# A change to a kernel

A Trainium2 kernel in raw Bass. Each change is traced through the code before it is run; then its result is given, and at the end why.

## The inputs

From the reference program:

~~~python
kernel_name = 'mk_vit_tower_cls_d1_tok_img256_r4_d1f86f'
~~~

The reference program's inputs, by name, type and shape:

~~~text
x: float32 [64, 64, 64, 1]
cls_tok: float32 [1, 1, 64]
L0_tok_p_w: float32 [3, 32]
L0_tok_p_b: float32 [32]
L0_tok_fw1: float32 [4, 32, 32, 12, 12, 2]
L0_tok_fw2: float32 [4, 32, 32, 12, 12, 2]
L0_tok_w_w: float32 [4, 32, 32]
L0_tok_w_b: float32 [4, 32]
L0_tok_bn_g: float32 [4, 32]
L0_tok_bn_b: float32 [4, 32]
L0_tok_q_w: float32 [32, 1]
L0_tok_q_b: float32 [1]
L0_attn_kln_weight: float32 [8, 1, 8]
L0_attn_kln_bias: float32 [8, 1, 8]
L0_attn_vln_weight: float32 [8, 1, 8]
L0_attn_vln_bias: float32 [8, 1, 8]
L0_ffn_router_w: float32 [8, 64]
L0_ffn_w1: float32 [8, 64, 64]
L0_ffn_b1: float32 [8, 64]
L0_ffn_w2: float32 [8, 64, 64]
L0_ffn_b2: float32 [8, 64]
~~~

## The kernel

This version passes the check below. Parts that the changes do not touch are left out, as marked.

~~~python
import numpy as np
import concourse.bass as bass
from concourse import mybir
from contextlib import ExitStack
BATCH, SIDE, CHANNELS, LAYERS = 64, 64, 32, 4
KX_HALF, KY = 12, 12
KX = 2 * KX_HALF
KYH = KY // 2
POSITIONS = SIDE * SIDE
SAMPLES = BATCH * POSITIONS
QUAD = 4
QUADS = BATCH // QUAD
FEATURE_ROWS = 3
FEATURED = 28
PASSES = LAYERS - 1
# ... lines 16 to 18 left out
DIM = HEADS * HEAD_DIM
# ... lines 20 to 31 left out
    for half in range(2):
# ... lines 33 to 37 left out
    for half in range(2):
# ... lines 39 to 65 left out
def shape_tables():
# ... lines 67 to 71 left out
    average = (p[:, None] % 32 == p[None, :] % 32).astype(np.float32) / QUAD
# ... lines 73 to 88 left out
def tower_kernel(nc, images, p_rows, p_cols, mode_w, conv_w, conv_t, layer_cols, q_cols, cls_tok, head_rows,
# ... lines 90 to 104 left out
    with ctx:
        def sem(name):
            return ctx.enter_context(nc.semaphore(name))
        def sems(name, n=2):
            return [sem(f"{name}{i}") for i in range(n)]
# ... lines 110 to 114 left out
        ps = ctx.enter_context(nc.psum_tensor("ps", [128, 8, 512], fp32))
        view = lambda at, n: arena[:, at:at + n]
        A_MODES = 0
        A_RING = A_MODES + BATCH * KY * KX_HALF
        A_OUT = A_RING + HELD * 768
        A_P = A_OUT + 2 * POSITIONS
        A_G = A_P + POSITIONS
# ... lines 122 to 125 left out
        half = lambda tile, h: tile[:, 2048 * h:2048 * h + 2048]
# ... lines 127 to 141 left out
        part = view(A_OUT + POSITIONS, 48 * CHANNELS).rearrange("p (k c) -> p k c", c=CHANNELS)
# ... lines 143 to 153 left out
        stream = [*buf_b, *buf_a, view(A_MODES, POSITIONS), view(A_MODES + POSITIONS, POSITIONS), view(A_P, POSITIONS)]
# ... lines 155 to 166 left out
        ident, average, image_of = masks[:, 0:128], masks[:, 128:256], masks[:, 256:288]
# ... lines 168 to 180 left out
        energy = take(3 * KY + 2)
        sums_oo, sums_ox = energy[:, 0:KY], energy[:, KY:3 * KY]
        lone_energy, other_energy = energy[:, 3 * KY:3 * KY + 1], energy[:, 3 * KY + 1:3 * KY + 2]
        energy_w, weighed = take(3 * KY + 2), take(3 * KY + 2)
# ... lines 185 to 188 left out
        cols2, pair_sums = take(2), take(2)
        (x2_sum, m_sum, w01, zero_sum, r1, r2, r3, mean, var, root, inv, t2, t4, qp, q4, qbias, eps_col,
# ... lines 191 to 194 left out
        expconv = take(FEATURED * CHANNELS)
        mode_q = take(32)
        hrows = take(256)
# ... lines 198 to 204 stand in the diff
        layer_in = sem("layer_in")
        tables_in, late_in, zeroed, grids_in = sem("tables_in"), sem("late_in"), sem("zeroed"), sem("grids_in")
        img_turned, part_full, spect_full = sem("img_turned"), sem("part_full"), sem("spect_full")
# ... lines 208 to 210 left out
        spread_full_0, spread_ev_0 = sem("first_full"), sems("first_ev")
        first_st = sem("first_st")
        feats_zero, f_in = sem("feats_zero"), sems("f_in", FEATS)
        modes_st, last_st, late_st = sems("modes_st"), sem("last_st"), sem("late_st")
        w_in, signed = sems("w_in", KY), sem("signed")
        mix_full, mix_ev, mix_sq = sem("mix_full"), sem("mix_ev"), sem("mix_sq")
# ... lines 217 to 223 stand in the diff
        ld = [sems("ld_a"), sems("ld_b")]
        g_in, g_first = sems("g_in", 3), sems("g_first")
        map_st = sems("map_st")
        turn_done = sem("turn_done")
        a_full, a_free = sems("a_full"), sems("a_free")
# ... lines 229 to 235 left out
        kl_in, xl_full, xl_ev, xl_st, gl_in = sem("kl_in"), sem("xl_full"), sem("xl_ev"), sem("xl_st"), sems("gl_in")
        stream_in, fin_full = sems("stream_in", 7), sem("fin_full")
        bank_full, bank_ev, line_st = sem("bank_full"), sem("bank_ev"), sems("line_st")
# ... lines 239 to 244 left out
        top[0] = A_P
# ... lines 246 to 253 left out
        assert top[0] <= A_P
        h1, n2 = kk, vk
        outt = view(A_P + 4 * COLS, 2048 + 128)
# ... lines 257 to 280 left out
        job_full = sems("job_full")
        job_ev = sems("job_ev")
# ... lines 283 to 289 left out
        stored = sem("stored")
# ... lines 291 to 296 left out
        tok_st = sems("tok_st", len(GROUPS))
# ... lines 298 to 302 left out
        def wait_full(eng, k):
            eng.wait_ge(job_full[k % 2], k // 2 + 1)
        def wait_evacuated(eng, k):
            eng.wait_ge(job_ev[k % 2], k // 2 + 1)
# ... lines 307 to 331 left out
        def sync_tokens(sp):
            o = as_slots(dev)
            for i in range(2):
                sp.wait_ge(out_ready, i + 1)
                for e in range(2):
                    sp.dma_start(out[32 * i + e:32 * i + 32:2, 1:TOKENS, :].rearrange("s t d -> t s d"),
                                 o[64 * e:64 * e + 64, 16 * i:16 * i + 16, :]).then_inc(stored, 16)
            sp.wait_ge(out_ready, 3)
            sp.dma_start(out[:, 0, :], o[0:BATCH, BATCH // 2, :]).then_inc(stored, 16)
            sp.wait_ge(stored, 80)
# ... lines 342 to 353 left out
        def scalar_tokens(act):
            def evac(k, dst, rows, width):
                wait_full(act, k)
                src = ps[0:rows, bank(k):bank(k) + 4, :].rearrange("p b n -> p (b n)")[:, 0:width]
# ... lines 358 to 376 left out
            def gelu(p):
                for i, (at, n) in enumerate(PARTS[0:2]):
                    k = J_UP + 2 * p + i
                    wait_full(act, k)
                    src = ps[:, bank(k):bank(k) + 4, :].rearrange("p b n -> p (b n)")[:, 0:n]
# ... lines 382 to 397 left out
        def tensor_tokens(pe):
# ... lines 399 to 402 left out
            def turn(k, tiles, source, rows):
# ... lines 404 to 601 left out
        def vector_chain(dve, links):
            def link(ins):
                links[0] += 1
                ins.then_inc(vchain, 1)
                dve.wait_ge(vchain, links[0])
# ... lines 607 to 614 left out
            def masked(k, at):
                wait_full(dve, k)
                src = ps[:, bank(k):bank(k) + 2, :].rearrange("p b (i d) -> p (b i) d", d=DIM)
# ... lines 618 to 645 left out
            def rest(i):
                k, (at, n) = (J_N2T, J_N2T2, J_N2C)[i], PARTS[i]
                dve.wait_ge(n2_high, i + 1)
                src = ps[64:128, bank(k):bank(k) + 4, :].rearrange("p b n -> p (b n)")[:, 0:n]
# ... lines 650 to 655 left out
            for whole, high, low in ((w1, w1h, w1l), (router, rth, rtl)):
                nc.vector.tensor_copy(high, whole).then_inc(parted, 1)
                dve.wait_ge(parted, 1 if whole is w1 else 3)
                nc.vector.tensor_tensor(low, whole, high.bitcast(fp32), ALU.subtract).then_inc(parted, 1)
# ... lines 660 to 725 left out
            for p in range(EXPERTS // 2):
                for j, (at, n) in enumerate(SPREAD):
# ... lines 728 to 730 left out
                    src = ps[:, b:b + 2, :].rearrange("p b n -> p (b n)")[:, 0:n]
# ... lines 732 to 781 left out
        def mode_of(l, u):
            return KY * l + u
        GROUPED = 4 * KYH
        def group_of(l, n):
            return GROUPED * l + n
        def first_half(l):
            return ORDER[l][0] // 8
        LAST_SIX = ((KYH - 1, 0), (KYH - 1, 1), (KYH - 2, 2), (KYH - 2, 3), (KYH - 1, 2), (KYH - 1, 3))
        def place_of(n):
            return divmod(n, 4) if n < GROUPED - 6 else LAST_SIX[n - (GROUPED - 6)]
        def turn_of(p, r):
            return GROUPED - 6 + LAST_SIX.index((p, r)) if (p, r) in LAST_SIX else 4 * p + r
# ... lines 794 to 797 left out
        def mix_order(l):
            groups = list(range(GROUPED)) if l < PASSES else []
            steps = []
            for u in range(KY):
                for turn in range(2):
# ... lines 803 to 829 stand in the diff
            return (256 * (2 * l + 2), (512 + 16 * POOLS) * l + 256)[batch % 2]
        def per_map(l):
            return 128 if l < PASSES - 1 else 32
        def stores(l, n):
            return sum(MOVED * per_map(i) for i in range(l)) + n * per_map(l)
# ... lines 835 to 854 stand in the diff
                                  both[64 * t:64 * t + 64, e, 8 * j:8 * j + 8]).then_inc(stored, 16)
        def first_tile(eng, l, p):
            for n in range(2):
                wait_group(eng, l, turn_of(p, n))
            q = ORDER[l][0]
            for t in range(2):
                for e in range(2):
# ... lines 862 to 867 stand in the diff
            shared = batch == LAST and a > 0
            n = 0
            for t in range(2):
                for j in range(2):
                    for r in range(2):
                        for m in range(2):
                            n += 1
                            if shared and n not in (range(3, 17, 3), range(1, 17, 3), range(2, 17, 3))[part]:
                                continue
                            q = min(ORDER[l][4 * batch + a:4 * batch + a + n_quads])
                            src = stage[batch % 2][64 * t + 32 * j:64 * t + 32 * j + 32, q % 4:q % 4 + n_quads]\
# ... lines 879 to 881 left out
                            eng.dma_start(dst, src).then_inc((modes_st[batch % 2], last_st, late_st)[part], 16)
        def last_tile(eng, t):
            for r in range(4):
                eng.dma_start(g_last[64 * t + r:64 * t + 4 * KY:4], line_d[:, t, r]).then_inc(gl_in[t], 16)
        def spectra_placed(eng, l):
            if l == 0:
                eng.wait_ge(modes_st[0], 256)
                eng.wait_ge(first_st, 256)
            else:
                for s in range(2):
                    eng.wait_ge(modes_st[s], (256 * (1 + 2 * l), (512 + 16 * POOLS) * l)[s])
                eng.wait_ge(last_st, 16 * SPS * l)
                eng.wait_ge(late_st, 16 * ACTS * l)
        block = ctx.enter_context(nc.Block())
        @block.sync
        def _(sp):
            for dst, src in ((img[0:BATCH, :], images), (fy.rearrange("p h n -> p (h n)"), fy_d), (fx, fx_d),
                             (masks, masks_d), (p0, p_rows[0:1, :].broadcast_to([128, 32]))):
                sp.dma_start(dst, src).then_inc(tables_in, 16)
            for j in range(QUAD):
# ... lines 902 to 907 left out
            for u in range(FEATS):
                n = min(FEATURED, BATCH - FEATURED * u)
                for r in range(4):
                    quarter = slice(1024 * r, 1024 * r + 1024)
# ... lines 912 to 917 left out
            for j in range(QUAD):
                for r in range(2):
                    for m in range(2):
                        at = 144 * (2 * r + m)
                        dst = modes_run[64 * m + 32 * r:64 * m + 32 * r + 32, 32:64]\
                            .rearrange("p (q j) t n -> p j q (t n)", j=QUAD)[:, j]
                        sp.dma_start(dst, first_stage[1][32 * j:32 * j + 32, :, at:at + 144]).then_inc(first_st, 16)
            def map_store(l, i, h):
                dst = maps_d[l, ORDER[l][i], :, 2048 * h:2048 * h + 2048]
                if l < PASSES - 1:
                    blocks = dst.rearrange("(g c) (j n) -> j c g n", g=4, j=QUAD)
                    for j in range(QUAD):
                        src = half(h_out(l, i), h)[32 * j:32 * j + 32].rearrange("c (g n) -> c g n", g=4)
                        sp.dma_start(blocks[j], src).then_inc(map_st[i % 2], 16)
                else:
                    sp.dma_start(dst, half(h_out(l, i), h)).then_inc(map_st[i % 2], 16)
            def input_load(l, i, h):
                sp.dma_start(half(h_in(l, i), h), maps_d[l - 1, ORDER[l][i], :, 2048 * h:2048 * h + 2048])\
                  .then_inc(ld[i % 2][h], 16)
            def g_load(l, i):
                q = ORDER[l][i]
                for t in range(2):
                    sp.dma_start(gtile[i % 3][64 * t:64 * t + 4 * KY],
                                 half_d[t, q].rearrange("y r g n -> (y r) g n"))\
                      .then_inc(g_in[i % 3], 16)
            def mix(l):
                for p in range(KYH - 2):
                    store_inverse(sp, l, p, 0)
# ... lines 946 to 965 stand in the diff
                            sp.wait_ge(a_free[pair], set_of(l, "out", i, h) + 1)
                        sp.wait_ge(clipped, quad_of(l, i) + 1)
# ... lines 968 to 972 left out
            for l in range(PASSES):
# ... lines 974 to 977 left out
            def stream_load(k):
                sp.dma_start(stream[slot(k)], maps_d[PASSES - 1, CONSUMED[k]]).then_inc(stream_in[slot(k)], 16)
            for s in range(2):
                sp.wait_ge(map_st[s], stores(PASSES, 0))
            for pair in range(2):
                sp.wait_ge(a_full[pair], PER_PASS * PASSES)
            stream_load(2)
            stream_load(3)
            sp.wait_ge(x2_ev, mode_of(LAYERS - 1, 6) + 1)
            stream_load(4)
            sp.wait_ge(x2_full, mode_of(LAYERS - 1, KY - 1) + 1)
# ... lines 989 to 1004 left out
        def _(pool):
# ... lines 1006 to 1015 left out
            for l in range(LAYERS):
                for j in range(QUAD):
                    pool.dma_start(wbd[l][32 * j:32 * j + 32, 32 * j:32 * j + 32], conv_w[l]).then_inc(layer_in, 16)
                if l == 0:
                    for dst, src in ((fyt.rearrange("p h n -> p (h n)"), fyt_d),
                                     (fx2.rearrange("p r n -> p (r n)"), fx2_d), (ix, ix_d), (iy, iy_d),
                                     (qcols, q_cols)):
                        pool.dma_start(dst, src).then_inc(layer_in, 16)
                pool.dma_start(lcols[l], layer_cols[l]).then_inc(layer_in, 16)
            for j in range(QUAD):
# ... lines 1026 to 1032 left out
            for j in range(QUAD):
                for r in range(2):
                    for m in range(2):
                        at = 144 * (2 * r + m)
                        dst = modes_run[64 * m + 32 * r:64 * m + 32 * r + 32, 0:32]\
                            .rearrange("p (q j) t n -> p j q (t n)", j=QUAD)[:, j]
# ... lines 1039 to 1042 left out
            def place(l, batch):
                parts = ((0, 2), (2, 2)) if batch == LAST else ((0, 4),)
                for a, n_quads in parts:
# ... lines 1046 to 1051 stand in the diff
                for ky in range(HELD, KY):
                    weights(l, ky)
                if l < PASSES:
                    pool.wait_ge(mix_full, mode_of(l, 0) + 1)
                    pool.wait_ge(signed, 2 * (KY * l + HELD))
# ... lines 1057 to 1059 left out
                    pool.wait_ge(pads_zero, 2 * l + 2)
                for ky in range(HELD, KY):
                    negate(l, ky)
# ... lines 1063 to 1068 stand in the diff
                    for ky in range(HELD):
                        weights(l + 1, ky)
                    for ky in range(HELD):
# ... lines 1072 to 1104 left out
        def _(act):
# ... lines 1106 to 1110 left out
            for h in range(2):
                act.wait_ge(part_full, h + 1)
                for ri in range(2):
                    src = ps[0:64, 2 * h:2 * h + 2, 0:384].rearrange("p b (c n) -> p n b c", c=4)
                    last = nc.scalar.copy(part[64 * ri:64 * ri + 64, :, 16 * h:16 * h + 16:2]
                                          .rearrange("p k (b c) -> p k b c", c=4), src[:, 48 * ri:48 * ri + 48])
                last.then_inc(part_a, 1)
            by_run = spect.rearrange("p (a t y k) -> p t y a k", a=4, t=2, y=KYH)
            def spect_part(copy, h):
                src = ps[:, 4 + h, 0:288].rearrange("p (y t a k) -> p t y a k", t=2, a=4, k=KX_HALF)
                for t in range(2):
                    last = copy(by_run[:, t, 3 * h:3 * h + 3], src[:, t])
                return last
            act.wait_ge(spect_full, 1)
            spect_part(nc.scalar.copy, 0).then_inc(spect_a, 1)
            def first_evac(copy, q):
                return copy(first_stage[q // 8][:, q % 8].rearrange("p (r n) -> p r n", r=2),
                            ps[:, 4 + 2 * (q % 2):6 + 2 * (q % 2), 0:288])
            for q in range(0, QUADS, 2):
                act.wait_ge(spread_full_0, q + 1)
                first_evac(nc.scalar.copy, q).then_inc(spread_ev_0[0], 1)
            def mixed_target(l, u):
                if l < PASSES:
# ... lines 1134 to 1136 left out
            def mix(l):
                for what, n, part in mix_order(l):
                    if what == "half" and part:
                        i = mode_of(l, n)
                        act.wait_ge(mix_full, i + 1)
                        if n >= 4 and l < PASSES:
                            act.wait_ge(x2_ev, i - 3)
                            act.wait_ge(kx_turned, 2 * (KYH * l + n // 2 - 1))
# ... lines 1145 to 1157 stand in the diff
            def relu(l, q, h):
                if q >= 2:
                    act.wait_ge(map_st[q % 2], stores(l, q // 2))
                    act.wait_ge(h_turned, 2 * quad_of(l, q - 2) + 2)
                for pair in range(2 if h else 1):
                    act.wait_ge(a_full[pair], set_of(l, "out", q, h) + 1)
                    nc.scalar.activation(half(h_out(l, q), h)[:, 1024 * pair:1024 * pair + 1024],
                                         ps[:, 2 * pair:2 * pair + 2, :].rearrange("p b n -> p (b n)"), ACT.Relu,
                                         bias=shift[l], scale=scale[l]).then_inc(a_free[pair], 1)
            def square(l, q, h):
                for pair in range(2 if h else 1):
                    act.wait_ge(a_full[pair], set_of(l, "next", q, h) + 1)
                    src = ps[:, 2 * pair:2 * pair + 2, :]
                    i = 4 * q + 2 * h + pair
                    nc.scalar.activation(src, src, ACT.Square, accum_out=sums_x2[:, i:i + 1])\
                        .then_inc(a_free[pair], 1)
            def modes_evac(l, q, b):
# ... lines 1175 to 1178 left out
                nc.scalar.copy(stage[batch % 2][:, ORDER[l][q] % 4].rearrange("p (a y k) -> p y a k", a=8, y=KYH)
                               [:, 3 * b:3 * b + 3],
                               ps[:, 4 + b, 0:288].rearrange("p (y a k) -> p y a k", y=3, a=8)).then_inc(xs_ev, 1)
            for l in range(PASSES):
                mix(l)
                act.wait_ge(norm_ready, l + 1)
                for q in range(QUADS + 1):
                    if q < QUADS:
                        relu(l, q, 0)
                    if q:
                        square(l, q - 1, 0)
                    if q < QUADS:
                        relu(l, q, 1)
                    if q:
                        modes_evac(l, q - 1, 0)
# ... lines 1194 to 1199 stand in the diff
            nc.scalar.copy(packed[:, 0:2048], ps[:, 4:8, :].rearrange("p b n -> p (b n)")).then_inc(pm_ev, 1)
            act.wait_ge(pm_full, 2)
            nc.scalar.copy(packed[0:64, 2048:2560], ps[0:64, 4, :]).then_inc(pm_ev, 1)
            act.wait_ge(xl_full, 1)
            act.wait_ge(pm_st, 16 * 6)
            nc.scalar.copy(x_last.rearrange("p (b n) -> p b n", b=2), ps[:, 5:7, 0:384]).then_inc(xl_ev, 1)
# ... lines 1206 to 1208 left out
            for g in range(4):
                act.wait_ge(bank_full, g + 1)
                for rows in (slice(0, 32), slice(64, 96)):
# ... lines 1212 to 1222 left out
        def _(pe):
# ... lines 1224 to 1234 left out
            for ky in range(KY):
                last = nc.tensor.matmul(ps[:, 4 + ky // 6, 48 * (ky % 6):48 * (ky % 6) + 48],
                                        part[:, 4 * ky:4 * ky + 4, :].rearrange("p j c -> p (j c)"), fx,
# ... lines 1238 to 1261 left out
            def mode_products(l, u, turn):
                i, s, p, h = mode_of(l, u), u % 2, u // 2, u % 2
                pe.wait_ge(signed, 2 * mode_of(l, 2 * p + 1) + 2)
                if u >= 2:
                    pe.wait_ge(mix_sq, i - 1)
                for k in range(3 * turn, 3 * turn + 3):
                    for e in range(2):
                        for m in range(2):
                            rows = slice(64 * m, 64 * m + 64)
                            last = nc.tensor.matmul(ps[64 * e:64 * e + 64, 2 * s + m, 0:384]
                                                    .rearrange("p (b k) -> p k b", b=BATCH)[:, k],
                                                    ring[2 * p + e][rows, 6 * h + k, :],
# ... lines 1274 to 1289 stand in the diff
                    pe.wait_ge(kx_turned, 2 * (KYH * l + p) + r // 2 + 1)
                if n == 0:
# ... lines 1292 to 1301 stand in the diff
                    rows = slice(64 * e, 64 * e + 64)
                    last = nc.tensor.matmul(ps[:, b + e, :], ix[rows, :], kxin(l, p)[rows, 512 * c:512 * c + 512],
                                            start=True, stop=True)
# ... lines 1305 to 1311 stand in the diff
                    pe.wait_ge(gam_read, 1)
                else:
# ... lines 1314 to 1316 left out
                for what, n, part in mix_order(l):
                    if what == "half":
                        mode_products(l, n, part)
                    elif what == "inverse":
                        inverse(l, n)
                    elif what == "sums":
                        sums(l)
            def free_pair(l, kind, q, h, pair):
# ... lines 1325 to 1333 stand in the diff
                        rows = slice(32 * r, 32 * r + 32)
                        at = 2048 * h + 512 * x
# ... lines 1336 to 1338 left out
            def out_set(l, q, h):
# ... lines 1340 to 1345 left out
                elif l:
# ... lines 1347 to 1351 left out
                else:
                    u, at = QUAD * q // FEATURED, 128 * (q % (FEATURED // QUAD))
                    pe.wait_ge(conv_exp, 1)
                    pe.wait_ge(f_in[u], 16 * 8)
                    for pair in range(2):
                        free_pair(l, "out", q, h, pair)
                        for g in (2 * pair, 2 * pair + 1):
                            rows = slice(32 * g, 32 * g + 32)
                            nc.tensor.matmul(ps[:, g, :], expconv[rows, at:at + 128],
                                             feats[u][rows, 512 * h:512 * h + 512], start=True, stop=False)
                if h == 0 and q == 0:
                    for parity in range(2):
                        pe.wait_ge(g_first[parity], first_written(l, KYH))
                elif h == 0:
                    pe.wait_ge(g_in[s], tile_use(l, q))
                for i, turn in enumerate(TURNS):
                    if i >= 2:
                        pe.wait_ge(turn_done, 2 * (2 * quad_of(l, q) + h) + i - 1)
                    for n in range(2):
                        for half_x, b in turn:
                            rows = slice(64 * half_x, 64 * half_x + 48)
# ... lines 1373 to 1380 left out
            def y_transform(l, q, yh):
# ... lines 1382 to 1389 left out
                for x in range(4):
                    for r in range(4):
                        rows = slice(32 * r, 32 * r + 32)
                        here = turned[rows, 2048 * yh:2048 * yh + 2048]
                        src = here.rearrange("p (h g n) -> p g h n", h=2, g=4)[:, x]
# ... lines 1395 to 1441 left out
            def last_inverse(c):
                for i, turn in enumerate(TURNS):
                    if i >= 2:
                        pe.wait_ge(turn_done, 4 * QUADS * PASSES + 2 * c + i - 1)
# ... lines 1446 to 1485 left out
        def _(dve):
            links = [0]
            def link(ins):
                links[0] += 1
                ins.then_inc(vchain, 1)
                dve.wait_ge(vchain, links[0])
            tt, ts, stt = nc.vector.tensor_tensor, nc.vector.tensor_scalar, nc.vector.scalar_tensor_tensor
# ... lines 1493 to 1517 left out
            for h in range(2):
                dve.wait_ge(part_full, h + 1)
                for ri in range(2):
                    src = ps[64:128, 2 * h:2 * h + 2, 0:384].rearrange("p b (c n) -> p n b c", c=4)
# ... lines 1522 to 1528 left out
            src = ps[:, 5, 0:288].rearrange("p (y t a k) -> p t y a k", t=2, a=4, k=KX_HALF)
# ... lines 1530 to 1569 left out
            def of_mode(l, u):
                if l < PASSES:
                    return mixed(l, u // 2).rearrange("p (b x) -> p b x", b=BATCH)[:, :, 0:KX]\
                        .rearrange("p b (m h k) -> p h m b k", m=2, h=2)[:, u % 2]
                return last_modes[:, u // 2].rearrange("p (m h k b) -> p h m b k", m=2, h=2, b=BATCH)[:, u % 2]
            def scratch(l):
                tile = spectra if l < PASSES else turned
                return (tile[:, at:at + 768].rearrange("p (m b k) -> p m b k", m=2, b=BATCH) for at in (0, 768))
            def pairs_of(l, u, o):
                own, held = scratch(l)
                link(ttr(out=held[0:64, 0], in0=o[0:64, 0], in1=o[0:64, 1], scale=1.0, scalar=0.0, op0=ALU.mult,
                         op1=ALU.add, accum_out=pair_sums[0:64, u:u + 1]))
            def mode_sums(l, u):
                i = mode_of(l, u)
                o = of_mode(l, u)
                b = skip_bank(l, u)
                dve.wait_ge(mix_ev, i + 1)
                dve.wait_ge(x2_full, i + 1)
# ... lines 1588 to 1600 left out
            def first_sums(l):
# ... lines 1602 to 1606 left out
                link(tt(cols2[:, 1:2], m_sum, real, ALU.mult))
                link(ts(t2, m_sum, 1.0 / BATCH, None, ALU.mult))
                link(ts(junk_row, first_row, t2, None, ALU.subtract))
                link(ttr(out=first_row, in0=junk_row, in1=junk_row, scale=1.0, scalar=0.0, op0=ALU.mult, op1=ALU.add,
                         accum_out=zero_sum))
            def squares_of_first(l):
                own, held = scratch(l)
                pairs_of(l, 0, own)
                link(ttr(out=held, in0=own, in1=own, scale=1.0, scalar=0.0, op0=ALU.mult, op1=ALU.add,
                         accum_out=sums_oo[:, 0:1]))
            def turn_kx(l, p):
                if p == 0:
                    dve.wait_ge(pads_zero, 2 * l + 2)
# ... lines 1620 to 1625 stand in the diff
                src = mixed(l, p).rearrange("p (b x) -> p b x", b=BATCH)[:, 32 * j:32 * j + 32]
                dst = kxin(l, p)[:, 1024 * j:1024 * j + 1024].rearrange("p (b o) -> p b o", o=32)
                nc.vector.transpose(dst, src).then_inc(kx_turned, 1)
            def early_sums(l):
                dve.wait_ge(mix_sq, mode_of(l, 1) + 1)
# ... lines 1631 to 1648 left out
            def norm_sums(l):
                dve.wait_ge(mix_sq, mode_of(l, KY - 1) + 1)
                dve.wait_ge(x2_ev, mode_of(l, KY - 1) + 1)
                ttr(out=weighed, in0=energy, in1=energy_w, scale=1.0, scalar=0.0, op0=ALU.mult, op1=ALU.add,
# ... lines 1653 to 1660 stand in the diff
            def norm(l):
                dve.wait_ge(root_ready, l + 1)
                link(nc.vector.reciprocal(inv, root))
                link(tt(scale[l], inv, lcols[l][:, 1:2], ALU.mult))
                link(stt(out=shift[l], in0=scale[l], scalar=t2, in1=lcols[l][:, 2:3], op0=ALU.mult, op1=ALU.add))
# ... lines 1666 to 1680 stand in the diff
                            turn_kx(l, n // 2)
                        if n == 2:
                            first_sums(l)
                        if n == 4:
# ... lines 1685 to 1694 stand in the diff
                        norm(l)
            def relu(l, q):
                if q >= 2:
                    dve.wait_ge(map_st[q % 2], stores(l, q // 2))
                dst = half(h_out(l, q), 0)[:, 1024:2048]
                dve.wait_ge(a_full[1], set_of(l, "out", q, 0) + 1)
                ts(dst, ps[:, 2:4, :].rearrange("p b n -> p (b n)"), scale[l], shift[l], ALU.mult, ALU.add)\
                    .then_inc(a_free[1], 1)
                dve.wait_ge(a_free[1], set_of(l, "out", q, 0) + 1)
                ts(dst, dst, 0.0, None, ALU.max).then_inc(clipped, 1)
            def square(l, q):
# ... lines 1706 to 1709 left out
            def turn_map(l, q, h):
                n = quad_of(l, q)
                for pair in range(2):
                    dve.wait_ge(a_free[pair], set_of(l, "out", q, h) + 1)
                dve.wait_ge(clipped, n + 1)
# ... lines 1715 to 1722 stand in the diff
            def turn_spectra(l, q):
                n = quad_of(l, q)
                dve.wait_ge(y_full, n + 1)
# ... lines 1726 to 1733 stand in the diff
                    nc.vector.transpose(dst, src).then_inc(y_turned, 1)
            for l in range(PASSES):
                mix(l)
                for q in range(QUADS + 1):
                    if q < QUADS:
                        relu(l, q)
                    if q:
                        square(l, q - 1)
# ... lines 1742 to 1747 left out
            ts(q4, qcols[:, 0:1], 1.0 / QUAD, None, ALU.mult).then_inc(q_ready, 1)
            link(ts(mode_q[:, 4:32], image_of[:, 4:32], qp, None, ALU.mult))
            ts(mode_q[:, 0:4].rearrange("p (r e) -> p e r", r=2), image_of[:, 0:4].rearrange("p (e r) -> p e r", e=2), qp,
# ... lines 1751 to 1756 left out
            ts(placed[:, 60:64], image_of[:, 0:4], f1, None, ALU.mult).then_inc(z_ready, 1)
# ... lines 1758 to 1762 left out
def laid_out(x, cls_tok, L0_tok_p_w, L0_tok_p_b, L0_tok_fw1, L0_tok_fw2, L0_tok_w_w, L0_tok_w_b, L0_tok_bn_g,
# ... lines 1764 to 1770 left out
    mode_w = np.stack([f, f[:, :, :, :, :, ::-1]], axis=3).reshape(LAYERS, KY, 128, KX_HALF * 64)
    cols = np.stack([a(L0_tok_w_b), a(L0_tok_bn_g), a(L0_tok_bn_b)], axis=2)
    layer_cols = np.tile(cols, (1, QUAD, 1))
    q_cols = np.stack([np.tile(a(L0_tok_q_w)[:, 0], QUAD), np.tile(a(L0_tok_q_b), 128)], axis=1)
# ... lines 1775 to 1800 left out
~~~

## The check

Each version is built for the chip and then run in the instruction-level simulator with its race detector on. The run must end, and the outputs must be finite and agree with the reference within bounds. A version can fail by a data race, a semaphore race, a deadlock, NaN or inf, wrong values, a read of memory that it has not written, or a refusal by the build. The simulator fills memory that was never written with NaN and refuses most reads of bytes that still belong to an earlier tile.

## Change 1, to the kernel above

~~~diff
--- before.py
+++ after.py
@@ -198,7 +198,7 @@
         stats = take(12 * QUADS)
         gtile = [t.rearrange("p (x n) -> p x n", x=16) for t in (take(2048), *xhalf[0:2])]
         x_pair = [view(at, 4096).rearrange("p (e n) -> p e n", e=2)
-                  for at in (A_G, A_P, A_G, A_P, A_G + 2048, A_P)]
+                  for at in (A_G, A_P, A_G, A_P, A_G + 2048, A_MODES)]
         SCRATCH = top[0]
         top[0] += 4 * SLOTS + 3 * SLOTS * HEADS
         assert top[0] <= ARENA, top[0]
@@ -217,7 +217,7 @@
         x2_full, x2_ev = sem("x2_full"), sem("x2_ev")
         kx_turned, pads_zero = sem("kx_turned"), sem("pads_zero")
         ix_full, ix_ev, ix_st = sem("ix_full"), sems("ix_ev"), sems("ix_st", 4)
-        late_half = sem("late_half")
+        late_half = sems("late_half")
         cols_ready, cols_full, var_ready, root_ready = (sem("cols_ready"), sem("cols_full"), sem("var_ready"),
                                                         sem("root_ready"))
         norm_ready = sem("norm_ready")
@@ -803,27 +803,32 @@
                     steps.append(("half", u, turn))
                     if 2 * u + turn >= AHEAD and groups:
                         steps.append(("inverse", groups.pop(0), 0))
+                    if turn and u < KY - 1:
+                        steps += [("square", u, 0), ("cross", u, 0)]
             tail = [("inverse", n, 0) for n in groups]
-            return steps + tail[0:1] + [("sums", 0, 0)] + tail[1:2] + [("root", 0, 0)] + tail[2:3] + [("norm", 0, 0)] + tail[3:]
+            last = [("cross", KY - 1, 0), *tail[0:2], ("square", KY - 1, 0), *tail[2:3], ("sums", 0, 0), *tail[3:4],
+                    ("root", 0, 0), *tail[4:5], ("norm", 0, 0), *tail[5:6]]
+            return steps + last
         LAST_GROUPS = GROUPED - AHEAD
-        LAST_BANKS = (6, 4, 2, 6, 4, 6)
-        LAST_BEFORE = (17, None, None, 18, 19, 21)
-        LAST_BY = (0, 0, 1, 0, 1, 0)
+        LAST_BANKS = (0, 6, 4, 0, 6, 4)
+        LAST_BEFORE = (None, 17, None, 18, 19, 20)
+        LAST_BY = (0, 0, 1, 0, 0, 1)
         def inverse_bank(n):
             return 6 if n < LAST_GROUPS else LAST_BANKS[n - LAST_GROUPS]
-        def evac_by(n):
-            return LAST_BY[n - LAST_GROUPS] if n >= LAST_GROUPS else 0 if n % 2 else 1
-        def evac_of(l, n):
-            who = evac_by(n)
-            whole = sum(evac_by(i) == who for i in range(GROUPED))
-            return who, whole * l + sum(evac_by(i) == who for i in range(n + 1))
+        def shared(n):
+            return n < LAST_GROUPS - 1 and n % 2 == 1
+        def copied_by(n, who):
+            return shared(n) or who == (LAST_BY[n - LAST_GROUPS] if n >= LAST_GROUPS else 0)
+        def copies(l, n, who):
+            return sum(copied_by(i, who) for i in range(GROUPED)) * l + sum(copied_by(i, who) for i in range(n + 1))
         def wait_group(eng, l, n):
-            who, count = evac_of(l, n)
-            eng.wait_ge(ix_ev[who], count)
+            for who in range(2):
+                if copied_by(n, who):
+                    eng.wait_ge(ix_ev[who], copies(l, n, who))
         def skip_bank(l, u):
             return 6 if u == 1 or (l == PASSES and u % 2) else 4
         def half_stored(l, p, i):
-            return 64 * ((KYH // 2 - (p % 2 and i)) * l + p // 2)
+            return 64 * ((KYH // 2 - i) * l + p // 2)
         def first_written(l, p):
             return 64 * (KYH // 2 * l + p // 2)
         def staged(l, batch):
@@ -835,20 +840,21 @@
         def loads(l, n):
             return 16 * (MOVED * (l - 1) + n)
         TURNS = (((0, 0), (1, 1)), ((0, 2), (1, 3)), ((0, 1), (1, 0)), ((0, 3), (1, 2)))
-        def inverse_evac(copy, l, n):
+        def inverse_evac(copy, l, n, banks):
             b, c, p = inverse_bank(n), chunk(l, n), place_of(n)[0]
-            return copy(x_pair[p][:, :, 512 * c:512 * c + 512], ps[:, b:b + 2, :])
+            return copy(x_pair[p][:, banks, 512 * c:512 * c + 512], ps[:, b + banks.start:b + banks.stop, :])
         def staging_free(eng, l, n):
             p, r = place_of(n)
-            eng.wait_ge(ix_st[2 * (p % 2) + r // 2], half_stored(l, p, r // 2))
-            if p >= 2:
+            if p < KYH - 1:
+                eng.wait_ge(ix_st[2 * (p % 2) + r // 2], half_stored(l, p, r // 2))
+            if 2 <= p < KYH - 1:
                 eng.wait_ge(g_first[p % 2], first_written(l, p))
         def store_inverse(eng, l, p, i):
             for n in range(2):
                 wait_group(eng, l, turn_of(p, 2 * i + n))
             j = (i + first_half(l)) % 2
             both = x_pair[p].rearrange("p e (q n) -> p e q n", n=128)
-            stored = late_half if (p, i) == (KYH - 1, 1) else ix_st[2 * (p % 2) + i]
+            stored = late_half[p % 2] if p >= KYH - 2 and i else ix_st[2 * (p % 2) + i]
             for e in range(2):
                 for t in range(2):
                     eng.dma_start(half_d[t, 8 * j:8 * j + 8, 2 * p + e].rearrange("q r g n -> (r g) q n"),
@@ -862,6 +868,11 @@
                     row = 64 * t + 4 * (2 * p + e)
                     eng.dma_start(gtile[0][row:row + 4].rearrange("r g n -> r (g n)").rearrange("r (g n) -> r g n", g=16),
                                   x_pair[p][64 * t:64 * t + 64, e, 128 * q:128 * q + 128]).then_inc(g_first[p % 2], 16)
+        def last_pair_gone(eng, l):
+            eng.wait_ge(ix_st[2], half_stored(l, KYH + 1, 0))
+            for late in late_half:
+                eng.wait_ge(late, 64 * (l + 1))
+            eng.wait_ge(g_first[1], first_written(l, KYH + 1))
         LAST = QUADS // 4 - 1
         SPS, ACTS, POOLS = 6, 5, 5
         def place_part(eng, l, batch, a, n_quads, part):
@@ -946,20 +957,21 @@
                     store_inverse(sp, l, p, 1)
                 store_inverse(sp, l, KYH - 2, 0)
                 store_inverse(sp, l, KYH - 1, 0)
-                store_inverse(sp, l, KYH - 2, 1)
+                sp.wait_ge(ix_st[1], half_stored(l, KYH - 2, 1))
+                sp.wait_ge(g_first[0], first_written(l, KYH - 2))
                 sp.wait_ge(ix_st[0], half_stored(l, KYH, 0))
                 sp.wait_ge(ix_st[2], half_stored(l, KYH + 1, 0))
-                sp.wait_ge(ix_st[1], half_stored(l, KYH - 2, 1))
-                sp.wait_ge(g_first[0], first_written(l, KYH - 2))
                 g_load(l, 1)
-                sp.wait_ge(ix_st[1], half_stored(l, KYH, 1))
+                sp.wait_ge(late_half[0], 64 * (l + 1))
                 sp.wait_ge(g_first[0], first_written(l, KYH))
                 g_load(l, 2)
             def layer_pass(l):
                 for s in range(2):
                     sp.wait_ge(map_st[s], stores(l, 0))
                 sp.wait_ge(ix_st[2], half_stored(l, KYH + 1, 0))
-                sp.wait_ge(late_half, 64 * (l + 1))
+                sp.wait_ge(ix_st[3], half_stored(l, KYH - 1, 1))
+                for late in late_half:
+                    sp.wait_ge(late, 64 * (l + 1))
                 for i in range(QUADS - KEPT):
                     for h in range(2):
                         for pair in range(2):
@@ -1046,6 +1058,7 @@
                     pool.wait_ge(xs_ev, 2 * quad_of(l, 4 * batch + a + n_quads - 1) + 2)
                     if batch == 0:
                         pool.wait_ge(x2_full, mode_of(l, KY - 1) + 1)
+                        last_pair_gone(pool, l)
                     place_part(pool, l, batch, a, n_quads, 0)
             for l in range(LAYERS):
                 spectra_placed(pool, l)
@@ -1063,6 +1076,8 @@
                 if l < PASSES:
                     for p in range(KYH):
                         first_tile(pool, l, p)
+                    pool.wait_ge(ix_st[2], half_stored(l, KYH + 1, 0))
+                    store_inverse(pool, l, KYH - 2, 1)
                     store_inverse(pool, l, KYH - 1, 1)
                 if l + 1 < LAYERS:
                     pool.wait_ge(xs_ev, 2 * quad_of(l, 0) + 2)
@@ -1145,13 +1160,16 @@
                         src = ps[:, 2 * (n % 2):2 * (n % 2) + 2, 0:384]
                         nc.scalar.copy(mixed_target(l, n), src.rearrange("p m (b k) -> p m b k", b=BATCH))\
                             .then_inc(mix_ev, 1)
+                    elif what == "square":
+                        i = mode_of(l, n)
+                        src = ps[:, 2 * (n % 2):2 * (n % 2) + 2, 0:384]
                         act.wait_ge(mix_ev, i + 1)
                         nc.scalar.activation(src, src, ACT.Square, accum_out=sums_oo[:, n:n + 1] if n else unused)\
                             .then_inc(mix_sq, 1)
-                    elif what == "inverse" and evac_of(l, n)[0] == 0:
+                    elif what == "inverse" and copied_by(n, 0):
                         act.wait_ge(ix_full, group_of(l, n) + 1)
                         staging_free(act, l, n)
-                        inverse_evac(nc.scalar.copy, l, n).then_inc(ix_ev[0], 1)
+                        inverse_evac(nc.scalar.copy, l, n, slice(0, 1 if shared(n) else 2)).then_inc(ix_ev[0], 1)
                     elif what == "root":
                         act.wait_ge(var_ready, l + 1)
                         nc.scalar.activation(root, var, ACT.Sqrt, bias=eps_col).then_inc(root_ready, 1)
@@ -1194,6 +1212,7 @@
                         square(l, q - 1, 1)
                         modes_evac(l, q - 1, 1)
                 act.wait_ge(xs_ev, 2 * QUADS * (l + 1))
+                last_pair_gone(act, l)
                 place_part(act, l, LAST, 2, 2, 2)
             mix(LAYERS - 1)
             act.wait_ge(pm_full, 1)
@@ -1274,16 +1293,17 @@
                                                     modes[rows, :, e, p, 6 * h + k], start=True, stop=True)
                 if turn:
                     last.then_inc(mix_full, 1)
-                elif i:
+                    skip_products(l, u)
+            def skip_products(l, u):
+                i, p, h = mode_of(l, u), u // 2, u % 2
+                if i:
                     pe.wait_ge(x2_ev, i - 1 if u in (1, 2) or l == PASSES else i)
-                for m in range(2):
-                    e = (turn + m) % 2
+                for m, e in ((0, 0), (1, 1), (0, 1), (1, 0)):
                     rows = slice(64 * m, 64 * m + 64)
                     last = nc.tensor.matmul(ps[64 * e:64 * e + 64, skip_bank(l, u) + m, 0:384],
                                             wbd[l][rows, 64 * m:64 * m + 64], modes[rows, :, e, p, 6 * h:6 * h + 6],
                                             start=True, stop=True)
-                if turn:
-                    last.then_inc(x2_full, 1)
+                last.then_inc(x2_full, 1)
             def inverse(l, n):
                 (p, r), b, c = place_of(n), inverse_bank(n), chunk(l, n)
                 if n % 2 == 0:
@@ -1292,10 +1312,10 @@
                     pe.wait_ge(x2_ev, mode_of(l, 1) + 1)
                 elif n < LAST_GROUPS:
                     wait_group(pe, l, n - 1)
-                elif n == LAST_GROUPS + 1:
+                elif n == LAST_GROUPS:
+                    pe.wait_ge(mix_sq, mode_of(l, KY - 2) + 1)
+                elif n == LAST_GROUPS + 2:
                     pe.wait_ge(x2_ev, mode_of(l, KY - 1) + 1)
-                elif n == LAST_GROUPS + 2:
-                    pe.wait_ge(mix_sq, mode_of(l, KY - 1) + 1)
                 else:
                     wait_group(pe, l, LAST_BEFORE[n - LAST_GROUPS])
                 for e in range(2):
@@ -1305,7 +1325,7 @@
                 last.then_inc(ix_full, 1)
             def sums(l):
                 pe.wait_ge(cols_ready, l + 1)
-                nc.tensor.matmul(ps[:, 0, 0:2], average, cols2, start=True, stop=True).then_inc(cols_full, 1)
+                nc.tensor.matmul(ps[:, 2, 0:2], average, cols2, start=True, stop=True).then_inc(cols_full, 1)
             def mix(l):
                 spectra_placed(pe, l)
                 if l == 0:
@@ -1325,9 +1345,9 @@
                 if SETS[kind, q, h]:
                     pe.wait_ge(a_free[pair], set_of(l, kind, q, h))
                 elif pair == 0:
+                    wait_group(pe, l, LAST_GROUPS + 3)
+                else:
                     pe.wait_ge(var_ready, l + 1)
-                else:
-                    wait_group(pe, l, LAST_GROUPS + 2)
             def blocks32(w, source, h, pair, last_one):
                 for x in range(4):
                     for r in (2 * pair, 2 * pair + 1):
@@ -1620,6 +1640,8 @@
                 if p >= 2:
                     dve.wait_ge(ix_full, group_of(l, 4 * (p - 1)))
                 turn_half(l, p, 0)
+                if p == 0:
+                    pairs_of(l, 1, of_mode(l, 1))
                 turn_half(l, p, 1)
             def turn_half(l, p, i):
                 j = (i + first_half(l)) % 2
@@ -1653,8 +1675,8 @@
                     accum_out=cols2[:, 0:1]).then_inc(cols_ready, 1)
             def spread_of(l):
                 dve.wait_ge(cols_full, l + 1)
-                link(ts(mean, ps[:, 0, 1:2], float(QUAD) / SAMPLES, None, ALU.mult))
-                link(ts(t2, ps[:, 0, 0:1], float(QUAD) / SAMPLES, None, ALU.mult))
+                link(ts(mean, ps[:, 2, 1:2], float(QUAD) / SAMPLES, None, ALU.mult))
+                link(ts(t2, ps[:, 2, 0:1], float(QUAD) / SAMPLES, None, ALU.mult))
                 ts(var, t2, 0.0, None, ALU.max).then_inc(var_ready, 1)
                 link(tt(t4, mean, lcols[l][:, 0:1], ALU.add))
                 link(tt(t2, lcols[l][:, 0:1], t4, ALU.subtract))
@@ -1666,15 +1688,15 @@
                 dve.sem_inc(norm_ready, 1)
             def mix(l):
                 for what, n, part in mix_order(l):
-                    if what == "half" and part:
+                    if what == "cross":
+                        if n == KY - 1 and l < PASSES:
+                            dve.wait_ge(ix_full, group_of(l, 4 * (KYH - 2)))
+                            dve.wait_ge(mix_ev, mode_of(l, n) + 1)
+                            turn_half(l, KYH - 1, 0)
                         mode_sums(l, n)
-                        if n == 1:
+                        if n == 1 and l == PASSES:
                             pairs_of(l, 1, of_mode(l, 1))
                         if n == KY - 1:
-                            if l < PASSES:
-                                dve.wait_ge(ix_full, group_of(l, 4 * (KYH - 2)))
-                                turn_half(l, KYH - 1, 0)
-                            norm_sums(l)
                             if l < PASSES:
                                 turn_half(l, KYH - 1, 1)
                         elif n % 2 and l < PASSES:
@@ -1685,10 +1707,12 @@
                             squares_of_first(l)
                         if n == 6:
                             early_sums(l)
-                    elif what == "inverse" and evac_of(l, n)[0] == 1:
+                    elif what == "inverse" and copied_by(n, 1):
                         dve.wait_ge(ix_full, group_of(l, n) + 1)
                         staging_free(dve, l, n)
-                        inverse_evac(nc.vector.tensor_copy, l, n).then_inc(ix_ev[1], 1)
+                        inverse_evac(nc.vector.tensor_copy, l, n, slice(1 if shared(n) else 0, 2)).then_inc(ix_ev[1], 1)
+                    elif what == "sums":
+                        norm_sums(l)
                     elif what == "root":
                         spread_of(l)
                     elif what == "norm":
@@ -1715,8 +1739,9 @@
                 if n:
                     dve.wait_ge(y_full, n)
                 if q == 0 and h == 0:
-                    dve.wait_ge(ix_st[2], half_stored(l, KYH + 1, 0))
-                    dve.wait_ge(late_half, 64 * (l + 1))
+                    for i in range(2):
+                        dve.wait_ge(ix_st[2 + i], half_stored(l, KYH - 1, i))
+                    dve.wait_ge(g_first[1], first_written(l, KYH - 1))
                 src = half(h_out(l, q), h).rearrange("p (b u y) -> p b u y", u=2, y=32)
                 dst = turned.rearrange("p (u h b c) -> p h b u c", u=2, h=2, c=32)[:, h]
                 nc.vector.transpose(dst, src).then_inc(h_turned, 1)
@@ -1726,8 +1751,8 @@
                 if n:
                     dve.wait_ge(xs_full, 2 * n)
                 if q == 0:
-                    for i in range(2):
-                        dve.wait_ge(ix_st[i], half_stored(l, KYH, i))
+                    dve.wait_ge(ix_st[0], half_stored(l, KYH, 0))
+                    dve.wait_ge(late_half[0], 64 * (l + 1))
                 for e in range(2):
                     src = ps[:, 4 + e:8:2, :].rearrange("p s (x c) -> p c x s", c=32)
                     dst = spectra.rearrange("p (k e c) -> p e c k", e=2, c=32)[:, e]
~~~

### Trace

**Step 1. The hunks in order.**
- `x_pair[5]` moves from A_P to A_MODES.
- `late_half` becomes two semaphores.
- `mix_order` gains "square" and "cross" steps and a new tail.
- `LAST_BANKS`, `LAST_BEFORE` and `LAST_BY` change. Odd groups below 17 are copied by both ScalarE and VectorE.
- `half_stored` counts 3 per layer for i=0 and 2 for i=1.
- `staging_free` waits for nothing at p=5, and `store_inverse` picks `late_half[p % 2]`.
- `last_pair_gone` is added for pool and act.
- The sync mix and layer pass have new waits. Pool stores (4,1) and (5,1).
- PE: skip products run whole after turn 1, inverse waits change, sums go to bank 2, and `free_pair` waits change.
- DVE: `pairs_of(l, 1)` moves, the order changes, and `turn_map` and `turn_spectra` have new waits.

**Step 2. Which group is which.** `LAST_BANKS` has six entries, so AHEAD is 6 and LAST_GROUPS is 18. Groups 0..17 are popped at 2u+turn = 6..23. Groups 16 and 17 are (4,0) and (4,1). Groups 18..23 are (5,0), (5,1), (4,2), (4,3), (5,2), (5,3).

**Step 3. Are the PSUM banks free?**
- Group 18 takes banks 0,1, last used by u=10. PE waits `mix_sq` for KY-2.
- Group 19 takes 6,7 after group 17.
- Group 20 takes 4,5 after `x2_ev` of u=11, whose skip bank is 4.
- Groups 21, 22 and 23 wait for 18, 19 and 20, the previous users of banks 0, 6 and 4.
- The sums use bank 2 after `cols_ready`. That follows `norm_sums`, which waits `mix_sq` of u=11, the last user of banks 2,3.
- Output pair 0 waits group 21 and pair 1 waits `var_ready`. Both reads of `ps[:, 2, ...]` are linked before it.

A shared copy reads bank b on ScalarE and b+1 on VectorE, so the two engines do not meet in one bank. `wait_group` then waits on both counters.

**Step 4. Can the new order deadlock?** Group 0 comes at half (3,0) and needs `kx_turned` from cross 1, which is earlier. Group 16 at (11,0) needs p=4, turned in cross 9. That turn waits `ix_full` for 12 groups, and 14 have been issued by half (9,1). Cross 11 waits for 16 groups, all earlier. PE skip u waits cross u-1, which DVE reaches first. In the tail PE group 20 waits cross 11 only, and ScalarE squares u=11 after copying 18 and 19, neither of which needs that square. No cycle appears.

**Step 5. Is A_MODES dead when group 18 lands there?** PE reads `modes` in both product functions. Group 18 follows the last skip product in PE order, and the Trainium skill's tensor engine page says matmuls complete in program order. The copy waits `ix_full` for group 18, so the reads are over. The refill by `place` waits `last_pair_gone` on pool and act. The sync part of the last batch comes after PE's first output set, which waits both `g_first` counters, and after sync's own waits on `ix_st[2]` and both late semaphores. Its exact `xs_ev` wait is left out.

**Step 6. Do the counters add up?** Stores per layer: `ix_st[0]` p=0,2,4; `ix_st[1]` p=0,2; `ix_st[2]` p=1,3,5; `ix_st[3]` p=1,3; one on each late semaphore. Each is 4 DMAs of 16, i.e. 64. For l=0, `half_stored(0, 7, 0)` is 192, `half_stored(0, 5, 1)` is 128 and late is 64. These totals match for every layer.

**Step 7. Which stores can be in flight together on one semaphore?** A count below the layer's total is meaningful only if the later store is issued after the earlier ones have landed. For p=3, `staging_free` waits `ix_st[2] >= 64*(3l+1)`, so store 3 follows store 1. For p=5 the old code waited `64*(3l+2)`. Now `if p < KYH - 1` skips it. Does another path order store (5,0) after store (3,0)?
- Sync issues (3,0), (3,1), (4,0), (5,0). `store_inverse` contains only `wait_group`.
- Groups 18 and 19 are copied by ScalarE. Its preceding staging waits for groups 16 and 17 are on `ix_st[0]` and `g_first[0]`.
- PE and DVE do not wait for `ix_st[2]` to count store (3,0) in this stretch.
- Pool's `ix_st[2]` wait stands after the copies of groups 18 and 19 and gates stores (4,1) and (5,1), not (5,0).

Nothing orders them. The DMA page warns that completion is not FIFO on one issuing engine, and that two DMAs in flight on one semaphore can fill each other's count.

**Step 8. Who waits the intermediate value?** `turn_map` at q=0, h=0 has `dve.wait_ge(ix_st[2 + i], half_stored(l, KYH - 1, i))`. With l=0, i=0 this is 128. Stores (1,0), (3,0) and (5,0) give 64 each. Part of (3,0) plus part of (5,0) can reach 128, for example 64+48+16. The old line waited the full 192. DVE then transposes into `turned`, while `x_pair[3]` at A_P may still be read by (3,0), if `turned` shares A_P as these waits imply.

**Step 9. Does an earlier dependency already imply 192?** DVE waits `a_free`, from ScalarE relu, from PE's `out_set(0, 0, 0)`. That PE call waits `conv_exp`, `f_in`, and both `g_first` at 192. The `g_first` increments come from `first_tile` on pool, before pool touches `ix_st[2]`. So the chain covers `g_first[1] >= 128`, whose p=3 and p=5 increments would otherwise mix the same way, but not `ix_st[2]`. For l of 1 or more the input load on sync might help; those lines are left out, and l=0 does not use it.

**Step 10. Remaining waits.** `ix_st[3] >= 64*(2l+2)` is the layer's total, so it has one meaning. `turn_spectra` uses totals on `ix_st[0]` and `late_half[0]`. `late_half[0]` follows groups 20 and 21, staged after `ix_st[1]`. `pairs_of(l, 1)` runs before the second `kx_turned` increment, and ScalarE's copy of mode 4 waits for two, so mode 1 is intact.

**Step 11. Weighing.** Banks, totals, order and the A_MODES reuse close. One place stays open: the wait at 64*(3l+2) on `ix_st[2]`, met in layer 0, can be satisfied by increments of store 5 in place of store 3. The forecast is a semaphore race reported there, with a data race on A_P as its physical consequence. The doubt is whether the detector treats one queue's increments as ordered.

Verdict before the run: it fails with a semaphore race (chance of passing: 30 in 100).

### Result

The version failed with a semaphore race.

~~~text
SemaphoreRace: DVE (I-14455) waits for semaphore $157 ix_st2 >= 128, which can be met by SP (I-153) (incremented it to 80), SP (I-154) (incremented it to 96), SP (I-155) (incremented it to 112), SP (I-156) (incremented it to 128) and also by SP (I-172) (incremented it to 144), SP (I-173) (incremented it to 160), SP (I-174) (incremented it to 176), SP (I-175) (incremented it to 192): on hardware the wait may pass after either.
~~~

## Trying a fix

Steps 7 and 8 found this: `ix_st2 >= 128` is `turn_map`'s layer 0 wait; SP I-153 to I-156 match store (3,0), I-172 to I-175 store (5,0). `staging_free` lost their order; SP must wait before (5,0). `g_first[1]` has the same slip; its total, which PE already awaits, mends it.

~~~diff
--- before.py
+++ after.py
@@ -957,4 +957,5 @@
                     store_inverse(sp, l, p, 1)
                 store_inverse(sp, l, KYH - 2, 0)
+                sp.wait_ge(ix_st[2], half_stored(l, KYH - 1, 0))
                 store_inverse(sp, l, KYH - 1, 0)
                 sp.wait_ge(ix_st[1], half_stored(l, KYH - 2, 1))
@@ -1742,5 +1743,5 @@
                     for i in range(2):
                         dve.wait_ge(ix_st[2 + i], half_stored(l, KYH - 1, i))
-                    dve.wait_ge(g_first[1], first_written(l, KYH - 1))
+                    dve.wait_ge(g_first[1], first_written(l, KYH + 1))
                 src = half(h_out(l, q), h).rearrange("p (b u y) -> p b u y", u=2, y=32)
                 dst = turned.rearrange("p (u h b c) -> p h b u c", u=2, h=2, c=32)[:, h]
~~~

Store (5,0) now issues after the 128 increments that DVE counts, so it cannot stand in for store (3,0). SP waits only on its own earlier stores, and Pool's tile copies do not need `turn_map`, so no cycle appears. Totals are unchanged and no space is taken. The remaining risk is a second fault that the first hid, perhaps at A_MODES or in left-out lines; a pass is more likely than not. Chance of passing: 70 in 100.

The patched version passed the check.

The pass confirms that ordering store (5,0) behind the counted stores ends the race; it was not run on a chip. The patch cures the fault and gives up the overlap of (5,0) with an unfinished (3,0). "SP must wait" is too strong: a semaphore of its own for (5,0) would also do. By Step 9's chain `g_first[1]` was no open race, as DVE's wait follows PE's wait for the total; no run tested that hunk alone.

## Why change 1 failed

Unless the waiter already knows that the count is reached, a DMA increment that a wait on DMA increments does not count is harmless only when it is ordered after that wait or after the increments that it counts; the message applies this rule. Before the change two things kept it: the staging wait at p = 5 and DVE's wait for the total. The Trainium skill's DMA page agrees, so a chip could let DVE pass with (3,0) still reading `x_pair[3]`. If `turned` overlaps A_P, and the packets of (3,0) are spread over several DMA engines, DVE could overwrite bytes that (3,0) has yet to read.

The trace in hindsight. The forecast was right; Steps 7 and 8 decided it. Step 4 is false in "PE skip u waits cross u-1": for u = 1, 2, and every u of the last layer, the value is `i - 1`, one mode earlier. It is also false in "PE group 20 waits cross 11 only": the number is even, so PE waits for `kx_turned` too, raised in cross 9. The no-cycle finding stands. Step 7's "meaningful only if" is too strict: a later store that is ordered after the wait itself is safe too. Step 8's overlap of `turned` with A_P is a guess from the waits. Steps 5 and 9 also lean on left-out lines. The pass supports the closed checks on banks, deadlock and A_MODES in the simulator. The result settles the doubt about one queue: the order in which SP issues two stores does not by itself order their increments.

To carry over. When a wait is dropped, check whether it also kept increments of one DMA semaphore in order, and recheck every wait for less than that semaphore's total: unless the waiter already knows that the count is reached, as DVE did for `g_first[1]`, each increment it does not count must come after the wait or after the increments it counts.
